# A change to a kernel

A Trainium2 kernel in raw Bass. Each change is traced through the code before it is run; then its result is given, and at the end why.

## The inputs

From the reference program:

~~~python
kernel_name = 'mk_adaln_ffn_d2_seqx_r4_6e4a70'
~~~

The reference program's inputs, by name, type and shape:

~~~text
x: float32 [64, 64, 256]
cond_512: float32 [64, 128]
L0_cond_weight: float32 [256, 256]
L0_cond_bias: float32 [256]
L0_cond_affine_w: float32 [256, 128]
L0_cond_affine_b: float32 [256]
L0_ffn_w1: float32 [1024, 256]
L0_ffn_conv_w: float32 [1024, 1, 3]
L0_ffn_conv_b: float32 [1024]
L0_ffn_w2: float32 [256, 1024]
L1_cond_W_dec: float32 [128, 7710]
L1_cond_b_dec: float32 [7710]
L1_cond_V: float32 [30, 256]
L1_ffn_W_fc: float32 [1024, 256]
L1_ffn_ln_w: float32 [1024]
L1_ffn_ln_b: float32 [1024]
L1_ffn_W_proj: float32 [256, 1024]
~~~

## The kernel

This version passes the check below. Parts that the changes do not touch are left out, as marked.

~~~python
from contextlib import ExitStack
import concourse.bass as bass
from concourse import mybir
F32 = mybir.dt.float32
F32R = mybir.dt.float32r
BF16 = mybir.dt.bfloat16
ALU = mybir.AluOpType
ACT = mybir.ActivationFunctionType
AX_X = mybir.AxisListType.X
P = 128
ROUND = 12582912.0
def adaln_ffn_program(
    nc: bass.Bass,
    x: bass.AP,
    x_t: bass.AP,
    cond_t: bass.AP,
    style_w: bass.AP,
    style_b: bass.AP,
    mod_w: bass.AP,
    mod_bias: bass.AP,
    w1_t: bass.AP,
    conv_w: bass.AP,
# ... lines 23 to 34 left out
):
    TOKENS, C = x.shape
    BATCHES = cond_t.shape[1]
    SEQ = TOKENS // BATCHES
    HID = w1_t.shape[2]
    RANK = dec_b.shape[2]
    CK = C // P
    HC = HID // P
    GT = 512
    GROUPS = TOKENS // GT
    GB = GT // SEQ
    TT = GT // P
    KP = 32
    WN = HID * C
    GAIN = float(P) ** -0.5
    POOL_MUL = 4
    DVE_MUL = HC - POOL_MUL
    with ExitStack() as ctx:
        def sb(name, shape, dt=F32):
            return ctx.enter_context(nc.sbuf_tensor(name, shape, dt))
        def pb(name, shape):
            return ctx.enter_context(nc.psum_tensor(name, shape, F32))
        def sem(name):
            return ctx.enter_context(nc.semaphore(name))
        xs = sb("xs", [P, GROUPS * TT * C])
        xs_t = xs[:, :].rearrange("p (g n) -> p g n", g=GROUPS)
        decw_s = xs[:, 0:RANK * C].rearrange("p (k c) -> p k c", k=RANK)
        cond_s = sb("cond_s", [P, BATCHES])
# ... lines 63 to 116 left out
        raw = {
            "w1": hid[:, 0:4, :].rearrange("p a b -> p (a b)"),
            "w2": hid[:, 4:8, :].rearrange("p a b -> p (a b)"),
            "fc": gelu[:, 1, 0:4, :].rearrange("p a b -> p (a b)"),
            "proj": gelu[:, 1, 4:8, :].rearrange("p a b -> p (a b)"),
        }
# ... lines 123 to 151 left out
        y_psum = sem("y_psum")
        y_scaled = sem("y_scaled")
        y_clipped = sem("y_clipped")
        y_maxed = sem("y_maxed")
# ... lines 156 to 173 left out
        hq_ready = sem("hq_ready")
        w2_psum = sem("w2_psum")
        x1_ready = sem("x1_ready")
        x1_kept = sem("x1_kept")
# ... lines 178 to 180 left out
        z_psum = sem("z_psum")
        z_biased = sem("z_biased")
        z_high = sem("z_high")
        z_split = sem("z_split")
# ... lines 185 to 193 left out
        def wait_past(eng, s, n):
            if not isinstance(n, int) or n > 0:
                eng.wait_ge(s, n)
        def num(g):
            j, s = g
            return s if isinstance(j, int) and j == 0 else 2 * j + s
        def half_of(g):
            j, s = g
            return s // 2 if isinstance(j, int) and j == 0 else j + s // 2
        def schedule(eng, step, first_loop=3):
            last_loop = first_loop + (GROUPS - 1 - first_loop) // 2 * 2
            first = first_loop % 2
            for i in range(-1, first_loop):
                step(0, i)
            with eng.Fori(first_loop // 2, last_loop // 2) as j:
                step(j, first)
                step(j, first + 1)
            for i in range(last_loop, GROUPS + 2):
                step(0, i)
        def stages(j, s):
            def at(d):
                if isinstance(j, int) and not 0 <= s + d < GROUPS:
                    return None
                return (j, s + d)
            return at(1), at(0), at(-1), at(-2)
        block = ctx.enter_context(nc.Block())
        @block.sync
        def _(sp):
            sp.dma_start(cond_s[:, :], cond_t).then_inc(ld_style, 16)
            sp.dma_start(stylew_s, style_w).then_inc(ld_style, 16)
            sp.dma_start(styleb_s[:, :], style_b).then_inc(ld_style, 16)
            sp.dma_start(modw_s[:, :, :], mod_w).then_inc(ld_mod, 16)
            sp.dma_start(bias_s[:, :], mod_bias.to_broadcast([P, C])).then_inc(ld_mod, 16)
            sp.dma_start(xt_in[:, 0, :, :], x_t[:, :, 0:GT]).then_inc(ld_xt[0], 16)
            sp.dma_start(raw["w1"], w1_t.rearrange("p a b -> p (a b)")).then_inc(ld_w["w1"], 16)
            sp.dma_start(raw["w2"], w2_t.rearrange("p a b -> p (a b)")).then_inc(ld_w["w2"], 16)
            sp.dma_start(convw_s[:, :, :], conv_w).then_inc(ld_conv, 16)
            sp.dma_start(convb_s[:, :], conv_b).then_inc(ld_conv, 16)
            sp.dma_start(xt_in[:, 1, :, :], x_t[:, :, GT:2 * GT]).then_inc(ld_xt[1], 16)
            sp.dma_start(decw_s, dec_w).then_inc(ld_dec, 16)
            sp.dma_start(decb_s[:, :, :], dec_b).then_inc(ld_dec, 16)
            sp.dma_start(declw_s, dec_last_w).then_inc(ld_dec, 16)
            sp.dma_start(declb_s[:, :], dec_last_b).then_inc(ld_dec, 16)
            sp.dma_start(raw["fc"], fc_t.rearrange("p a b -> p (a b)")).then_inc(ld_w["fc"], 16)
            sp.dma_start(raw["proj"], proj_t.rearrange("p a b -> p (a b)")).then_inc(ld_w["proj"], 16)
            sp.dma_start(v_s, v_t).then_inc(ld_ln, 16)
            sp.dma_start(lnw_s[:, :], ln_w).then_inc(ld_ln, 16)
            sp.dma_start(lnb_s[:, :], ln_b).then_inc(ld_ln, 16)
            sp.wait_ge(u_ready, 9)
            for g in range(GROUPS):
                sp.dma_start(xs_t[:, g, :].rearrange("p (t c) -> p t c", t=TT),
                             x[g * GT:(g + 1) * GT, :].rearrange("(t p) c -> p t c", p=P)).then_inc(ld_x, 16)
            def step(j, s):
                _, b, _, e = stages(j, s)
                if b is not None and not (isinstance(j, int) and s + 2 >= GROUPS):
                    g = num(b)
                    sp.wait_ge(xm_ready, CK * g + CK)
                    sp.dma_start(xt_in[:, s % 2, :, :], x_t[:, :, bass.ds(g * GT + 2 * GT, GT)])\
                      .then_inc(ld_xt[s % 2], 16)
                if e is not None:
                    g = num(e)
                    sp.wait_ge(out_ready, TT * g + TT)
                    sp.dma_start(out[bass.ds(g * GT, GT), :].rearrange("(t p) c -> p t c", p=P),
                                 xs[:, bass.ds(g * TT * C, TT * C)].rearrange("p (t c) -> p t c", t=TT))\
                      .then_inc(stored, 16)
            schedule(sp, step, first_loop=2)
            sp.wait_ge(stored, 16 * GROUPS)
        @block.gpsimd
        def _(pool):
# ... lines 263 to 270 left out
            def modulate(g):
# ... lines 272 to 282 left out
                nc.gpsimd.tensor_copy(
                    sel[:, :].rearrange("p (b t) -> p b t", b=GB),
                    ident2[:, bass.ds(n * GB, GB)].unsqueeze(2).broadcast_to([P, GB, SEQ])).then_inc(sel_ready, 1)
            def inverse_root(g, t):
                pool.wait_ge(ln_step, 4 * (TT * num(g) + t) + 4)
                nc.gpsimd.tensor_tensor(rstd[:, t:t + 1], ln_stat[:, 3, t:t + 1], minus_half[:, :], ALU.pow)\
                  .then_inc(rstd_ready, 1)
            def add_squares(g, chunks):
                n = num(g)
                total = square_sum[:, g[1] % 2, :]
                for c in chunks:
                    pool.wait_ge(square_done, HC * n + c + 1)
                    if c == 1:
                        wait_past(pool, proj_psum, TT * (n - 1))
                        nc.gpsimd.tensor_tensor(total, square[:, 0, :], square[:, 1, :], ALU.add)\
                          .then_inc(square_added, 1)
                    else:
                        pool.wait_ge(square_added, (HC - 1) * n + c - 1)
                        nc.gpsimd.tensor_tensor(total, total, square[:, c % 4, :], ALU.add)\
                          .then_inc(square_added, 1)
            def step(j, s):
                a, b, d, e = stages(j, s)
                if a is not None:
                    modulate(a)
                if d is not None:
                    n = num(d)
                    pool.wait_ge(l1_tables, 2)
                    for t in range(TT):
                        pool.wait_ge(x1_ready, TT * n + t + 1)
                        nc.gpsimd.tensor_tensor(xs[:, bass.ds(n * TT * C + t * C, C)], x1[:, t, :], lnb_proj[:, :],
                                                ALU.add).then_inc(x1_kept, 1)
                if e is not None:
                    inverse_root(e, 0)
                if d is not None:
                    add_squares(d, range(1, HC // 2))
                if e is not None:
                    inverse_root(e, 1)
                if b is not None:
                    n = num(b)
                    pool.wait_ge(scale_ready, n + 1)
                    for c in range(DVE_MUL, HC):
                        nc.gpsimd.tensor_tensor(hid[:, c, :], hid[:, c, :], scale_b[:, :], ALU.mult)\
                          .then_inc(mul_pool, 1)
                if e is not None:
                    inverse_root(e, 2)
                if d is not None:
                    add_squares(d, range(HC // 2, HC))
                if e is not None:
                    inverse_root(e, 3)
            schedule(pool, step)
        @block.scalar
        def _(act):
            act.wait_ge(setup_dve, 4)
            nc.scalar.activation(demod_b[:, 0, 0:C], demod_b[:, 1, 0:C], ACT.Sqrt).then_inc(setup_act, 1)
            for n, name in enumerate(raw):
                act.wait_ge(ld_w[name], 16)
                nc.scalar.activation(hq[:, 0:4, :].rearrange("p a b -> p (a b)"), raw[name], ACT.Abs,
                                     accum_out=wsum[:, n:n + 1]).then_inc(wsum_ready, 1)
                act.wait_ge(wsum_ready, n + 1)
            def centre_tap(n, c):
                act.wait_ge(h_psum, HC * n + c + 1)
                wait_past(act, hq_ready, HC // 2 * n)
                act.wait_ge(ld_conv, 32)
                nc.scalar.activation(hid[:, c, :], hbank[c % 4][:, :], ACT.Identity, bias=convb_s[:, c:c + 1],
                                     scale=convw_s[:, c, 1:2]).then_inc(tap1_done, 1)
            def silu(n, c):
                act.wait_ge(conv_done, HC * n + c + 1)
                nc.scalar.activation(hid[:, c, :], hid[:, c, :], ACT.Silu).then_inc(silu_done, 1)
            def take_demod(g, u):
                n = num(g)
                act.wait_ge(demod_psum, 2 * n + u + 1)
                wait_past(act, y_scaled, 2 * n)
                if isinstance(n, int) and n == 0:
                    act.wait_ge(setup_dve, 12)
                nc.scalar.activation(demod_b[:, u, :], gbank[0][:, :], ACT.Copy).then_inc(demod_ready, 1)
            def gelu_chunk(g, c):
                n, p = num(g), g[1] % 2
                act.wait_ge(f_psum, HC * n + c + 1)
                if c == 0:
                    act.wait_ge(l1_tables, 2)
                    wait_past(act, proj_psum, TT * (n - 1))
                nc.scalar.activation(gelu[:, p, c, :], hbank[c % 4][:, :], ACT.Gelu).then_inc(gelu_done, 1)
            def square_chunk(g, c):
                n, p = num(g), g[1] % 2
                act.wait_ge(gelu_done, HC * n + c + 1)
                if c >= 4:
                    act.wait_ge(square_added, (HC - 1) * n + max(c - 4, 1))
                else:
                    wait_past(act, square_added, (HC - 1) * n)
                nc.scalar.activation(square[:, c % 4, :], gelu[:, p, c, :], ACT.Square).then_inc(square_done, 1)
            def gelus(g, chunks):
                for c in chunks:
                    gelu_chunk(g, c)
                    if c > chunks[0]:
                        square_chunk(g, c - 1)
                square_chunk(g, chunks[-1])
            def step(j, s):
                a, b, d, e = stages(j, s)
                if b is not None:
                    n = num(b)
                    if isinstance(n, int) and n == 0:
                        act.wait_ge(wquant_step, 6)
                for c in range(HC):
                    if b is not None:
                        centre_tap(n, c)
                        if c >= 2:
                            silu(n, c - 2)
                    if c == 5 and d is not None:
                        m = num(d)
                        for k in range(CK):
                            act.wait_ge(x1t_psum, 2 * m + k + 1)
                            wait_past(act, z_psum, m)
                            nc.scalar.activation(x1_t[:, k, :], gbank[k][:, :], ACT.Copy).then_inc(x1t_ready, 1)
                if b is not None:
                    silu(n, HC - 2)
                    silu(n, HC - 1)
                if a is not None:
                    take_demod(a, 0)
                    take_demod(a, 1)
                if d is not None:
                    gelus(d, range(0, HC // 2))
                if b is not None:
                    act.wait_ge(u_copied, 9)
                    wait_past(act, z_psum, n)
                    for k in range(CK):
                        nc.scalar.activation(
                            u_g[:, k, :, :, :],
                            u_all[:, k, bass.ds(n * GB, GB), :].unsqueeze(2).broadcast_to([P, GB, P // KP, KP]),
                            ACT.Copy).then_inc(u_taken, 1)
                    act.wait_ge(scale_psum, n + 1)
                    wait_past(act, hq_ready, HC // 2 * n)
                    nc.scalar.activation(scale_b[:, :], gbank[0][:, :], ACT.Copy).then_inc(scale_ready, 1)
                if d is not None:
                    gelus(d, range(HC // 2, HC))
                if a is not None:
                    m = num(a)
                    for k in range(CK):
                        act.wait_ge(xqt_psum, 2 * m + k + 1)
                        wait_past(act, h_psum, HC * m)
                        nc.scalar.activation(xq_hi[:, k, :], gbank[k][:, :], ACT.Copy).then_inc(xq_hi_ready, 1)
            schedule(act, step)
        @block.vector
        def _(dve):
            dve.wait_ge(setup_pe, 1)
            for k in range(CK):
                nc.vector.tensor_scalar(style[:, k, :], hbank[0][:, k * BATCHES:(k + 1) * BATCHES], GAIN,
                                        styleb_s[:, k:k + 1], ALU.mult, ALU.add).then_inc(setup_dve, 1)
            style_sq = u_g[:, :, 0:2, :, :].rearrange("p k b q r -> p k (b q r)")[:, :, 0:2 * BATCHES]
            mod_sq = x1_t[:, :, 0:C]
            dve.wait_ge(ld_mod, 32)
            nc.vector.tensor_tensor(mod_sq, modw_s[:, :, :], modw_s[:, :, :], ALU.mult).then_inc(wscale_step, 1)
            dve.wait_ge(setup_dve, 2)
            nc.vector.tensor_tensor(style_sq[:, :, 0:BATCHES], style[:, :, :], style[:, :, :], ALU.mult)\
              .then_inc(wscale_step, 1)
            nc.vector.tensor_tensor(style_sq[:, :, BATCHES:2 * BATCHES], style[:, :, :], style[:, :, :], ALU.mult)\
              .then_inc(setup_dve, 1)
            dve.wait_ge(setup_pe, 2)
            ssum, root, t1, t2 = demod_b[:, 1, 0:C], demod_b[:, 0, 0:C], demod_b[:, 1, C:2 * C], demod_b[:, 0, C:2 * C]
            nc.vector.tensor_scalar(ssum, hbank[1][:, 0:C], 1e-8, None, ALU.add).then_inc(setup_dve, 1)
            dve.wait_ge(consts_ready, 6)
            nc.vector.tensor_tensor(ident2[:, :], ident[:, 0:BATCHES], ident[:, BATCHES:2 * BATCHES], ALU.add)\
              .then_inc(setup_dve, 1)
            dve.wait_ge(setup_act, 1)
            nc.vector.reciprocal(t1, root).then_inc(setup_dve, 1)
            dve.wait_ge(setup_dve, 6)
            nc.vector.tensor_tensor(t1, t1, ssum, ALU.mult).then_inc(setup_dve, 1)
            dve.wait_ge(setup_dve, 7)
            nc.vector.tensor_tensor(t1, t1, root, ALU.add).then_inc(setup_dve, 1)
# ... lines 451 to 464 left out
            def weight_scale(n):
                done = 5 + 4 * n
                dve.wait_ge(wtotal_ready, n + 1)
                nc.vector.tensor_scalar(wstat[:, n, 0:1], hbank[2 + n % 2][:, 0:1], 1.0 / WN, None, ALU.mult)\
                  .then_inc(wscale_step, 1)
                dve.wait_ge(wscale_step, done + 1)
                if n < 2:
                    nc.vector.tensor_scalar(wstat[:, n, 1:2], wstat[:, n, 0:1], 1e-5, None, ALU.max)\
                      .then_inc(wscale_step, 1)
                else:
                    nc.vector.tensor_scalar(wstat[:, n, 1:2], wstat[:, n, 0:1], 1e-6, None, ALU.add)\
                      .then_inc(wscale_step, 1)
                dve.wait_ge(wscale_step, done + 2)
                nc.vector.reciprocal(wstat[:, n, 2:3], wstat[:, n, 1:2]).then_inc(wscale_step, 1)
                dve.wait_ge(wscale_step, done + 3)
                nc.vector.reciprocal(wstat[:, n, 3:4], wstat[:, n, 2:3]).then_inc(wscale_step, 1)
                dve.wait_ge(wscale_step, done + 4)
            def ternary(n, name, to):
                w = raw[name]
                nc.vector.tensor_scalar(w, w, wstat[:, n, 2:3], ROUND, ALU.mult, ALU.add).then_inc(wquant_step, 1)
                dve.wait_ge(wquant_step, 3 * n + 1)
                nc.vector.tensor_scalar(w, w, -ROUND, 1.0, ALU.add, ALU.min).then_inc(wquant_step, 1)
                dve.wait_ge(wquant_step, 3 * n + 2)
                nc.vector.tensor_scalar(to, w, -1.0, None, ALU.max).then_inc(wquant_step, 1)
            def l1_setup():
# ... lines 490 to 504 left out
                weight_scale(2)
                ternary(2, "fc", raw["fc"])
                weight_scale(3)
                ternary(3, "proj", raw["proj"])
# ... lines 509 to 525 left out
                nc.vector.tensor_copy(lnb_proj[:, :], hbank[3][:, C:2 * C]).then_inc(l1_tables, 1)
            def demodulate(g, u):
                n = num(g)
                dve.wait_ge(y_psum, 2 * n + u + 1)
                dve.wait_ge(demod_ready, 2 * n + u + 1)
                wait_past(dve, xqt_psum, 2 * n)
                nc.vector.tensor_tensor(y[:, 2 * u:2 * u + 2, :].rearrange("p t c -> p (t c)"), gbank[1][:, :],
                                        demod_b[:, u, :], ALU.mult).then_inc(y_scaled, 1)
            def clip(g):
                n = num(g)
                dve.wait_ge(y_scaled, 2 * n + 2)
                nc.vector.tensor_scalar(y[:, :, :], y[:, :, :], 256.0, -256.0, ALU.min, ALU.max)\
                  .then_inc(y_clipped, 1)
                dve.wait_ge(y_clipped, n + 1)
                nc.vector.tensor_reduce(y_stat[:, 0, :], y[:, :, :], AX_X, ALU.max,
                                        apply_absolute_value=True).then_inc(y_maxed, 1)
# ... lines 542 to 563 left out
            def low_parts(g):
                n = num(g)
                for k in range(CK):
                    dve.wait_ge(xq_hi_ready, 2 * n + k + 1)
                    wait_past(dve, h_psum, HC * n)
                    nc.vector.tensor_tensor(xq_lo[:, k, :], gbank[k][:, :], xq_hi[:, k, :].bitcast(F32),
                                            ALU.subtract).then_inc(xq_lo_ready, 1)
            def tap0(n, c):
                dve.wait_ge(tap1_done, HC * n + c + 1)
                h = hbank[c % 4][:, :].rearrange("p (b t) -> p b t", b=GB)
                o = hid[:, c, :].rearrange("p (b t) -> p b t", b=GB)
                nc.vector.scalar_tensor_tensor(out=o[:, :, 1:SEQ], in0=h[:, :, 0:SEQ - 1], scalar=convw_s[:, c, 0:1],
                                               in1=o[:, :, 1:SEQ], op0=ALU.mult, op1=ALU.add).then_inc(tap0_done, 1)
            def tap2(n, c):
                dve.wait_ge(tap0_done, HC * n + c + 1)
                h = hbank[c % 4][:, :].rearrange("p (b t) -> p b t", b=GB)
                o = hid[:, c, :].rearrange("p (b t) -> p b t", b=GB)
                nc.vector.scalar_tensor_tensor(out=o[:, :, 0:SEQ - 1], in0=h[:, :, 1:SEQ], scalar=convw_s[:, c, 2:3],
                                               in1=o[:, :, 0:SEQ - 1], op0=ALU.mult, op1=ALU.add)\
                  .then_inc(conv_done, 1)
            def hidden_max(g):
                n = num(g)
                dve.wait_ge(silu_done, HC * n + HC)
                wait_past(dve, max_t_psum, n)
                nc.vector.tensor_reduce(hid_max[:, :], hid[:, :, :].rearrange("p c t -> p t c"), AX_X, ALU.max,
                                        apply_absolute_value=True).then_inc(hid_maxed, 1)
            def hidden_scale(g):
                n = num(g)
                dve.wait_ge(max_t_psum, n + 1)
                wait_past(dve, scale_psum, n)
                nc.vector.tensor_reduce(h_stat[:, 0, :], gbank[0][:, :].rearrange("p (t q) -> p t q", t=TT), AX_X,
                                        ALU.max).then_inc(h_scale, 1)
                dve.wait_ge(h_scale, 6 * n + 1)
                nc.vector.tensor_scalar(h_stat[:, 1, :], h_stat[:, 0, :], 1e-5, None, ALU.max).then_inc(h_scale, 1)
                dve.wait_ge(h_scale, 6 * n + 2)
                nc.vector.reciprocal(h_stat[:, 2, :], h_stat[:, 1, :]).then_inc(h_scale, 1)
                dve.wait_ge(h_scale, 6 * n + 3)
                nc.vector.tensor_scalar(h_stat[:, 3, :], h_stat[:, 2, :], 127.0, None, ALU.mult).then_inc(h_scale, 1)
                dve.wait_ge(h_scale, 6 * n + 4)
                nc.vector.reciprocal(h_stat[:, 4, :], h_stat[:, 3, :]).then_inc(h_scale, 1)
                dve.wait_ge(h_scale, 6 * n + 5)
                nc.vector.tensor_scalar(h_back[:, :], h_stat[:, 4, :], wstat[:, 1, 3:4], None, ALU.mult)\
                  .then_inc(h_scale, 1)
            def hidden_quantise(g):
                n = num(g)
                def rounded(c):
                    if c < DVE_MUL:
                        dve.wait_ge(mul_dve, DVE_MUL // 2 * n + c // 2 + 1)
                    else:
                        dve.wait_ge(mul_pool, POOL_MUL * n + c - DVE_MUL + 2)
                    nc.vector.tensor_scalar(hq[:, c:c + 2, :], hid[:, c:c + 2, :], ROUND, -ROUND, ALU.add, ALU.add)\
                      .then_inc(hq_ready, 1)
                dve.wait_ge(scale_ready, n + 1)
                wait_past(dve, w2_psum, 2 * n)
                for c in range(0, DVE_MUL, 2):
                    nc.vector.tensor_tensor(hid[:, c:c + 2, :], hid[:, c:c + 2, :],
                                            scale_b[:, :].unsqueeze(1).broadcast_to([P, 2, GT]), ALU.mult)\
                      .then_inc(mul_dve, 1)
                for c in range(0, HC, 2):
                    rounded(c)
            def residual(g):
                n = num(g)
                dve.wait_ge(h_scale, 6 * n + 6)
                dve.wait_ge(ld_x, 16 * GROUPS)
                for t in range(TT):
                    dve.wait_ge(w2_psum, 2 * n + t // 2 + 1)
                    wait_past(dve, x1t_psum, 2 * n)
                    wait_past(dve, x1_kept, TT * n)
                    nc.vector.scalar_tensor_tensor(
                        out=x1[:, t, :], in0=gbank[t // 2][:, (t % 2) * C:(t % 2 + 1) * C], scalar=h_back[:, t:t + 1],
                        in1=xs[:, bass.ds(n * TT * C + t * C, C)], op0=ALU.mult, op1=ALU.add).then_inc(x1_ready, 1)
            def split_z(g, part):
                n = num(g)
                if part == 0:
                    dve.wait_ge(z_psum, n + 1)
                    dve.wait_ge(u_copied, 9)
                    nc.vector.tensor_tensor(z[:, :].rearrange("p (b t) -> p b t", b=GB),
                                            gbank[1][:, :].rearrange("p (b t) -> p b t", b=GB),
                                            u_last[:, bass.ds(n * GB, GB)].unsqueeze(2).broadcast_to([P, GB, SEQ]),
                                            ALU.add).then_inc(z_biased, 1)
                if part == 1:
                    dve.wait_ge(z_biased, n + 1)
                    wait_past(dve, f_psum, HC * n)
                    nc.vector.tensor_copy(z_parts[:, :], z[:, :]).then_inc(z_high, 1)
                if part == 2:
                    dve.wait_ge(z_high, n + 1)
                    nc.vector.tensor_tensor(z_parts[64:128, :], z[64:128, :], z_parts[64:128, :].bitcast(F32),
                                            ALU.subtract).then_inc(z_split, 1)
            def ln_tile(g, t):
                n = num(g)
                at = 4 * TT * n + 4 * t
                pj = pbank[t % 2]
                dve.wait_ge(proj_psum, TT * n + t + 1)
                nc.vector.tensor_scalar(ln_stat[:, 0, t:t + 1], pj[:, C:C + 1], -1.0 / HID, None, ALU.mult)\
                  .then_inc(ln_step, 1)
                dve.wait_ge(ln_step, at + 1)
                nc.vector.tensor_tensor(ln_stat[:, 1, t:t + 1], ln_stat[:, 0, t:t + 1], ln_stat[:, 0, t:t + 1],
                                        ALU.mult).then_inc(ln_step, 1)
                wait_past(dve, out_ready, TT * n + max(t - 1, 0))
                dve.wait_ge(ln_step, at + 2)
                nc.vector.scalar_tensor_tensor(out=ln_stat[:, 2, t:t + 1], in0=pj[:, C + 1:C + 2], scalar=1.0 / HID,
                                               in1=ln_stat[:, 1, t:t + 1], op0=ALU.mult, op1=ALU.subtract)\
                  .then_inc(ln_step, 1)
                dve.wait_ge(ln_step, at + 3)
                nc.vector.tensor_scalar(ln_stat[:, 3, t:t + 1], ln_stat[:, 2, t:t + 1], 0.0, 1e-5, ALU.max, ALU.add)\
                  .then_inc(ln_step, 1)
                nc.vector.scalar_tensor_tensor(out=centred[:, t % 2, :], in0=wst_colsum[:, :],
                                               scalar=ln_stat[:, 0, t:t + 1], in1=pj[:, 0:C], op0=ALU.mult,
                                               op1=ALU.add).then_inc(proj_centred, 1)
            def finish_tile(g, t):
                n = num(g)
                dve.wait_ge(rstd_ready, TT * n + t + 1)
                dve.wait_ge(proj_centred, TT * n + t + 1)
                dve.wait_ge(x1_kept, TT * n + t + 1)
                xo = xs[:, bass.ds(n * TT * C + t * C, C)]
                nc.vector.scalar_tensor_tensor(out=xo, in0=centred[:, t % 2, :], scalar=rstd[:, t:t + 1], in1=xo,
                                               op0=ALU.mult, op1=ALU.add).then_inc(out_ready, 1)
            def step(j, s):
                a, b, d, e = stages(j, s)
                if isinstance(j, int) and s == 0:
                    l1_setup()
                if b is not None:
                    tap0(num(b), 0)
                for c in range(HC):
                    if b is not None:
                        if c + 1 < HC:
                            tap0(num(b), c + 1)
                        tap2(num(b), c)
                    if d is not None and c == 2:
                        residual(d)
                    if d is not None and 5 <= c:
                        split_z(d, c - 5)
                if e is not None:
                    ln_tile(e, 0)
                if a is not None:
                    demodulate(a, 0)
                if b is not None:
                    hidden_max(b)
                if a is not None:
                    demodulate(a, 1)
                if e is not None:
                    finish_tile(e, 0)
                if a is not None:
                    clip(a)
                if b is not None:
                    hidden_scale(b)
                if a is not None:
                    quantise(a)
                if e is not None:
                    ln_tile(e, 1)
                if b is not None:
                    hidden_quantise(b)
                if e is not None:
                    finish_tile(e, 1)
                    ln_tile(e, 2)
                if a is not None:
                    low_parts(a)
                if e is not None:
                    finish_tile(e, 2)
                    ln_tile(e, 3)
                if e is not None:
                    finish_tile(e, 3)
            weight_scale(0)
            ternary(0, "w1", w1q[:, :, :].rearrange("p a b -> p (a b)"))
            weight_scale(1)
            ternary(1, "w2", w2q[:, :, :].rearrange("p a b -> p (a b)"))
            schedule(dve, step)
        @block.tensor
        def _(pe):
            pe.wait_ge(ld_style, 48)
            for k in range(CK):
                mm = nc.tensor.matmul(hbank[0][:, k * BATCHES:(k + 1) * BATCHES], stylew_s[:, k * P:(k + 1) * P],
                                      cond_s[:, :], start=True, stop=True)
            mm.then_inc(setup_pe, 1)
            pe.wait_ge(setup_dve, 3)
            pe.wait_ge(wscale_step, 2)
            style_sq = u_g[:, :, 0:2, :, :].rearrange("p k b q r -> p k (b q r)")[:, :, 0:2 * BATCHES]
            for k in range(CK):
                mm = nc.tensor.matmul(
                    hbank[1][:, 0:C],
                    style_sq[:, k, :],
                    x1_t[:, k, 0:C], start=(k == 0), stop=(k == CK - 1))
            mm.then_inc(setup_pe, 1)
            def weight_total(n):
                pe.wait_ge(wsum_ready, n + 1)
                pe.wait_ge(consts_ready, 6)
                if n >= 2:
                    pe.wait_ge(wscale_step, 5 + 4 * (n - 2) + 1)
                nc.tensor.matmul(hbank[2 + n % 2][:, 0:1], ones[:, :], wsum[:, n:n + 1], start=True, stop=True)\
                  .then_inc(wtotal_ready, 1)
            def l1_setup():
                pe.wait_ge(ld_dec, 64)
                unit = 0
                for k in range(CK):
                    for r in range(0, RANK, 8):
                        m = min(8, RANK - r)
                        if unit >= 2:
                            pe.wait_ge(u_copied, unit - 1)
                        for q in range(m):
                            mm = nc.tensor.matmul(hbank[unit % 2][:, q * BATCHES:(q + 1) * BATCHES],
                                                  decw_s[:, r + q, k * P:(k + 1) * P], cond_s[:, :],
                                                  start=True, stop=True)
                        mm.then_inc(u_ready, 1)
                        unit += 1
                nc.tensor.matmul(gbank[1][:, 0:BATCHES], declw_s, cond_s[:, :], start=True, stop=True)\
                  .then_inc(u_ready, 1)
                weight_total(2)
                weight_total(3)
                pe.wait_ge(ld_ln, 48)
                pe.wait_ge(wquant_step, 9)
                fc = raw["fc"].rearrange("p (k n) -> p k n", k=CK)
                for m in range(2):
                    for k in range(CK):
                        mm = nc.tensor.matmul(pbank[m][:, :], v_s[:, k, :], fc[:, k, m * 512:(m + 1) * 512],
                                              start=(k == 0), stop=(k == CK - 1))
                    mm.then_inc(g_ready, 1)
                pe.wait_ge(wquant_step, 12 + HC)
                for c in range(HC):
                    nc.tensor.matmul(hbank[3][:, 0:C], ones[:, :], wst[:, c, 0:C], start=(c == 0), stop=(c == HC - 1))
                for c in range(HC):
                    mm = nc.tensor.matmul(hbank[3][:, C:2 * C], lnb_s[:, c:c + 1].broadcast_to([P, P]),
                                          raw["proj"][:, c * C:(c + 1) * C], start=(c == 0), stop=(c == HC - 1))
                mm.then_inc(lnsum_ready, 1)
            def modulated(g, u):
                n = num(g)
                pe.wait_ge(sel_ready, n + 1)
                if isinstance(n, int) and n == 0:
                    pe.wait_ge(setup_dve, 12)
                if u == 0:
                    wait_past(pe, x1t_ready, 2 * (n - 1))
                    wait_past(pe, xq_lo_ready, 2 * n)
                else:
                    pe.wait_ge(demod_ready, 2 * n + 1)
                for h in range(2):
                    t = 2 * u + h
                    pick = sel[:, t * P:(t + 1) * P]
                    mm = nc.tensor.matmul(gbank[0][:, h * C:(h + 1) * C], pick, demod_parts[:, :],
                                          start=True, stop=True)
                mm.then_inc(demod_psum, 1)
                pe.wait_ge(xm_ready, CK * n + CK)
                if u == 0:
                    wait_past(pe, x1t_ready, 2 * (n - 1))
                    wait_past(pe, xq_lo_ready, 2 * n)
                    wait_past(pe, z_biased, n - 1)
                else:
                    pe.wait_ge(y_scaled, 2 * n + 1)
                for h in range(2):
                    t = 2 * u + h
                    pick = sel[:, t * P:(t + 1) * P]
                    o = gbank[1][:, h * C:(h + 1) * C]
                    for k in range(CK):
                        nc.tensor.matmul(o, xm[:, k, t * P:(t + 1) * P], modw_s[:, k, :], start=(k == 0),
                                         stop=False)
                    mm = nc.tensor.matmul(o, pick, bias_parts[:, :], start=False, stop=True)
                mm.then_inc(y_psum, 1)
            def transpose_xq(g):
                n = num(g)
                pe.wait_ge(xq_ready, TT * n + TT)
                for k in range(CK):
                    if k == 0:
                        wait_past(pe, demod_ready, 2 * n + 2)
                        wait_past(pe, scale_ready, n)
                    else:
                        pe.wait_ge(y_scaled, 2 * n + 2)
                    for t in range(TT):
                        mm = nc.tensor.transpose(gbank[k][:, t * P:(t + 1) * P], y[:, t, k * P:(k + 1) * P],
                                                 ident[:, :])
                    mm.then_inc(xqt_psum, 1)
            def hidden(g, c, after_gelu):
                n = num(g)
                if c == 0:
                    pe.wait_ge(xq_lo_ready, 2 * n + 2)
                    if isinstance(n, int) and n == 0:
                        pe.wait_ge(wquant_step, 3)
                        pe.wait_ge(l1_tables, 2)
                if c >= 4:
                    pe.wait_ge(conv_done, HC * n + c - 3)
                else:
                    wait_past(pe, conv_done, HC * (n - 1) + c + 5)
                    if after_gelu:
                        wait_past(pe, gelu_done, HC * (n - 2) + c + 5)
                parts = [(q, k) for q in (xq_hi, xq_lo) for k in range(CK)]
                for m, (q, k) in enumerate(parts):
                    mm = nc.tensor.matmul(hbank[c % 4][:, :], w1q[:, k, c * P:(c + 1) * P], q[:, k, :],
                                          start=(m == 0), stop=(m == len(parts) - 1))
                mm.then_inc(h_psum, 1)
            def transpose_max(g):
                n = num(g)
                pe.wait_ge(hid_maxed, n + 1)
                wait_past(pe, demod_ready, 2 * (n + 1) + 2 if not isinstance(n, int) or n + 1 < GROUPS else 0)
                wait_past(pe, xq_lo_ready, 2 * n + 2)
                wait_past(pe, x1t_ready, 2 * n)
                for t in range(TT):
                    mm = nc.tensor.transpose(gbank[0][:, t * P:(t + 1) * P], hid_max[:, t * P:(t + 1) * P],
                                             ident[:, :])
                mm.then_inc(max_t_psum, 1)
            def spread_scale(g):
                n = num(g)
                pe.wait_ge(h_scale, 6 * n + 4)
                for t in range(TT):
                    mm = nc.tensor.matmul(gbank[0][:, t * P:(t + 1) * P], h_stat[:, 3, t:t + 1].broadcast_to([P, P]),
                                          ident[:, :], start=True, stop=True)
                mm.then_inc(scale_psum, 1)
            def second(g, u):
                n = num(g)
                if u == 0:
                    if isinstance(n, int) and n == 0:
                        pe.wait_ge(wquant_step, 6)
                    pe.wait_ge(hq_ready, HC // 2 * (n + 1))
                    pe.wait_ge(scale_ready, n + 1)
                    wait_past(pe, z_biased, n)
                    if not isinstance(n, int) or n + 1 < GROUPS:
                        pe.wait_ge(xq_lo_ready, 2 * (n + 1) + 2)
                for h in range(2):
                    t = 2 * u + h
                    for c in range(HC):
                        mm = nc.tensor.matmul(gbank[u][:, h * C:(h + 1) * C], hq[:, c, t * P:(t + 1) * P],
                                              w2q[:, c, :], start=(c == 0), stop=(c == HC - 1))
                mm.then_inc(w2_psum, 1)
            def transpose_x1(g):
                n = num(g)
                pe.wait_ge(x1_ready, TT * n + TT)
                for k in range(CK):
                    for t in range(TT):
                        mm = nc.tensor.transpose(gbank[k][:, t * P:(t + 1) * P], x1[:, t, k * P:(k + 1) * P],
                                                 ident[:, :])
                    mm.then_inc(x1t_psum, 1)
            def low_rank(g):
                n = num(g)
                pe.wait_ge(x1t_ready, 2 * n + 2)
                pe.wait_ge(u_taken, 2 * n + 2)
                for b in range(GB):
                    for k in range(CK):
                        mm = nc.tensor.matmul(gbank[1][:, b * SEQ:(b + 1) * SEQ],
                                              u_g[:, k, b, :, :].rearrange("p q r -> p (q r)"),
                                              x1_t[:, k, b * SEQ:(b + 1) * SEQ], start=(k == 0), stop=(k == CK - 1))
                mm.then_inc(z_psum, 1)
            def fc(g, chunks, after_conv):
                n = num(g)
                if isinstance(n, int) and n == 0:
                    pe.wait_ge(wquant_step, 12 + HC + 6)
                for c in chunks:
                    if c == 0:
                        pe.wait_ge(z_split, n + 1)
                    if c >= 4:
                        pe.wait_ge(gelu_done, HC * n + c - 3)
                    elif after_conv:
                        pe.wait_ge(conv_done, HC * (n + 1) + c + 5)
                    else:
                        wait_past(pe, gelu_done, HC * (n - 1) + c + 5)
                        wait_past(pe, conv_done, HC * n + c + 5)
                    nc.tensor.matmul(hbank[c % 4][:, :], g_parts[:, c * P:(c + 1) * P], z_parts[:, :], start=True,
                                     stop=True).then_inc(f_psum, 1)
            def project(g, t, chunks):
                n, p = num(g), g[1] % 2
                pj = pbank[t % 2]
                for c in chunks:
                    if c == 0:
                        pe.wait_ge(gelu_done, HC * n + HC)
                        if isinstance(n, int) and n == 0 and t == 0:
                            pe.wait_ge(wquant_step, 12 + HC + 6)
                        wait_past(pe, proj_centred, TT * n + max(t - 1, 0))
                        wait_past(pe, ln_step, 4 * (TT * n + max(t - 1, 0)))
                    nc.tensor.matmul(pj[:, 0:C + 1], gelu[:, p, c, t * P:(t + 1) * P], wst[:, c, :],
                                     start=(c == 0), stop=(c == HC - 1))
                if HC - 1 in chunks:
                    pe.wait_ge(square_added, (HC - 1) * n + HC - 1)
                    nc.tensor.matmul(pj[:, C + 1:C + 2], square_sum[:, p, t * P:(t + 1) * P], ones[:, 0:1], start=True,
                                     stop=True).then_inc(proj_psum, 1)
            def step(j, s):
                a, b, d, e = stages(j, s)
                if isinstance(j, int) and s == 0:
                    l1_setup()
                for c in range(HC):
                    if b is not None:
                        hidden(b, c, not isinstance(j, int) or s >= 2)
                    if d is not None and c < 2:
                        second(d, c)
                    if e is not None:
                        project(e, 0, [c])
                    if d is not None and c == 3:
                        transpose_x1(d)
                    if d is not None and c == 5:
                        low_rank(d)
                if a is not None:
                    modulated(a, 0)
                    modulated(a, 1)
                if e is not None:
                    project(e, 1, range(0, 4))
                if d is not None:
                    fc(d, range(0, 4), b is not None)
                if e is not None:
                    project(e, 1, range(4, HC))
                if b is not None:
                    transpose_max(b)
                if e is not None:
                    project(e, 2, range(0, 3))
                if b is not None:
                    spread_scale(b)
                for c in range(4, HC):
                    if d is not None:
                        fc(d, [c], b is not None)
                    if e is not None:
                        project(e, 2, [c - 1] if c < HC - 1 else [c - 1, c])
                if a is not None:
                    transpose_xq(a)
                if e is not None:
                    project(e, 3, range(HC))
            weight_total(0)
            weight_total(1)
            schedule(pe, step)
def _layout(i):
    import numpy as np
    def rows(a):
        a = np.asarray(a)
        return np.ascontiguousarray(a.reshape(a.shape[0] // 128, 128, -1).transpose(1, 0, 2))
    x = np.asarray(i["x"])
    b, s, c = x.shape
    x = np.ascontiguousarray(x.reshape(b * s, c))
    rank = i["L1_cond_V"].shape[0]
    dec_w = np.asarray(i["L1_cond_W_dec"]).reshape(-1, c + 1, rank)
    dec_b = np.asarray(i["L1_cond_b_dec"]).reshape(c + 1, rank)
    def quarters(a):
        a = np.asarray(a)
        padded = np.zeros((*a.shape[:-1], 32), a.dtype)
        padded[..., :rank] = a
        return np.ascontiguousarray(np.tile(padded, (1,) * (a.ndim - 1) + (4,)))
    def column(a):
        return np.ascontiguousarray(np.asarray(a).reshape(-1, 128).T)
    return {
        "x": x,
        "x_t": rows(x.T),
        "cond_t": np.ascontiguousarray(np.asarray(i["cond_512"]).T),
        "style_w": np.ascontiguousarray(np.asarray(i["L0_cond_affine_w"]).T),
        "style_b": column(i["L0_cond_affine_b"]),
# ... lines 999 to 1014 left out
def kernel(**inputs):
# ... lines 1016 to 1021 left out
    for name, a in _layout(inputs).items():
        arrays[f"in_{name}"] = a
        args[name] = nc.dram_tensor(f"in_{name}", a.shape, _mybir.dt.from_np(a.dtype), kind="ExternalInput").ap()
    shape = _np.asarray(inputs["x"]).shape
    args["out"] = nc.dram_tensor("out", (shape[0] * shape[1], shape[2]), F32, kind="ExternalOutput").ap()
# ... lines 1027 to 1030 left out
~~~

## The check

Each version is built for the chip and then run in the instruction-level simulator with its race detector on. The run must end, and the outputs must be finite and agree with the reference within bounds. A version can fail by a data race, a semaphore race, a deadlock, NaN or inf, wrong values, a read of memory that it has not written, or a refusal by the build. The simulator fills memory that was never written with NaN and refuses most reads of bytes that still belong to an earlier tile.

## Change 1, to the kernel above

~~~diff
--- before.py
+++ after.py
@@ -313,10 +313,6 @@
                                                 ALU.add).then_inc(x1_kept, 1)
                 if e is not None:
                     inverse_root(e, 0)
-                if d is not None:
-                    add_squares(d, range(1, HC // 2))
-                if e is not None:
-                    inverse_root(e, 1)
                 if b is not None:
                     n = num(b)
                     pool.wait_ge(scale_ready, n + 1)
@@ -324,11 +320,17 @@
                         nc.gpsimd.tensor_tensor(hid[:, c, :], hid[:, c, :], scale_b[:, :], ALU.mult)\
                           .then_inc(mul_pool, 1)
                 if e is not None:
+                    inverse_root(e, 1)
+                if d is not None:
+                    add_squares(d, range(1, 3))
+                if e is not None:
                     inverse_root(e, 2)
                 if d is not None:
-                    add_squares(d, range(HC // 2, HC))
+                    add_squares(d, range(3, HC - 2))
                 if e is not None:
                     inverse_root(e, 3)
+                if d is not None:
+                    add_squares(d, range(HC - 2, HC))
             schedule(pool, step)
         @block.scalar
         def _(act):
@@ -387,7 +389,9 @@
                         centre_tap(n, c)
                         if c >= 2:
                             silu(n, c - 2)
-                    if c == 5 and d is not None:
+                    if c == 5 and a is not None:
+                        take_demod(a, 0)
+                    if c == 3 and d is not None:
                         m = num(d)
                         for k in range(CK):
                             act.wait_ge(x1t_psum, 2 * m + k + 1)
@@ -397,10 +401,7 @@
                     silu(n, HC - 2)
                     silu(n, HC - 1)
                 if a is not None:
-                    take_demod(a, 0)
                     take_demod(a, 1)
-                if d is not None:
-                    gelus(d, range(0, HC // 2))
                 if b is not None:
                     act.wait_ge(u_copied, 9)
                     wait_past(act, z_psum, n)
@@ -413,13 +414,15 @@
                     wait_past(act, hq_ready, HC // 2 * n)
                     nc.scalar.activation(scale_b[:, :], gbank[0][:, :], ACT.Copy).then_inc(scale_ready, 1)
                 if d is not None:
-                    gelus(d, range(HC // 2, HC))
+                    gelus(d, range(0, HC // 2))
                 if a is not None:
                     m = num(a)
                     for k in range(CK):
                         act.wait_ge(xqt_psum, 2 * m + k + 1)
                         wait_past(act, h_psum, HC * m)
                         nc.scalar.activation(xq_hi[:, k, :], gbank[k][:, :], ACT.Copy).then_inc(xq_hi_ready, 1)
+                if d is not None:
+                    gelus(d, range(HC // 2, HC))
             schedule(act, step)
         @block.vector
         def _(dve):
@@ -621,12 +624,12 @@
                       .then_inc(mul_dve, 1)
                 for c in range(0, HC, 2):
                     rounded(c)
-            def residual(g):
+            def residual(g, u):
                 n = num(g)
                 dve.wait_ge(h_scale, 6 * n + 6)
                 dve.wait_ge(ld_x, 16 * GROUPS)
-                for t in range(TT):
-                    dve.wait_ge(w2_psum, 2 * n + t // 2 + 1)
+                for t in range(2 * u, 2 * u + 2):
+                    dve.wait_ge(w2_psum, 2 * n + u + 1)
                     wait_past(dve, x1t_psum, 2 * n)
                     wait_past(dve, x1_kept, TT * n)
                     nc.vector.scalar_tensor_tensor(
@@ -689,39 +692,36 @@
                         if c + 1 < HC:
                             tap0(num(b), c + 1)
                         tap2(num(b), c)
-                    if d is not None and c == 2:
-                        residual(d)
-                    if d is not None and 5 <= c:
-                        split_z(d, c - 5)
-                if e is not None:
-                    ln_tile(e, 0)
+                    if c < 2 and d is not None:
+                        residual(d, c)
+                    if c == 5 and a is not None:
+                        demodulate(a, 0)
                 if a is not None:
-                    demodulate(a, 0)
+                    demodulate(a, 1)
                 if b is not None:
                     hidden_max(b)
-                if a is not None:
-                    demodulate(a, 1)
-                if e is not None:
-                    finish_tile(e, 0)
-                if a is not None:
-                    clip(a)
+                if d is not None:
+                    for part in range(3):
+                        split_z(d, part)
                 if b is not None:
                     hidden_scale(b)
                 if a is not None:
+                    clip(a)
                     quantise(a)
                 if e is not None:
-                    ln_tile(e, 1)
+                    ln_tile(e, 0)
                 if b is not None:
                     hidden_quantise(b)
                 if e is not None:
-                    finish_tile(e, 1)
-                    ln_tile(e, 2)
+                    finish_tile(e, 0)
+                    ln_tile(e, 1)
                 if a is not None:
                     low_parts(a)
                 if e is not None:
+                    finish_tile(e, 1)
+                    ln_tile(e, 2)
                     finish_tile(e, 2)
                     ln_tile(e, 3)
-                if e is not None:
                     finish_tile(e, 3)
             weight_scale(0)
             ternary(0, "w1", w1q[:, :, :].rearrange("p a b -> p (a b)"))
@@ -804,7 +804,6 @@
                 if u == 0:
                     wait_past(pe, x1t_ready, 2 * (n - 1))
                     wait_past(pe, xq_lo_ready, 2 * n)
-                    wait_past(pe, z_biased, n - 1)
                 else:
                     pe.wait_ge(y_scaled, 2 * n + 1)
                 for h in range(2):
@@ -825,6 +824,7 @@
                         wait_past(pe, scale_ready, n)
                     else:
                         pe.wait_ge(y_scaled, 2 * n + 2)
+                        wait_past(pe, z_biased, n - 1)
                     for t in range(TT):
                         mm = nc.tensor.transpose(gbank[k][:, t * P:(t + 1) * P], y[:, t, k * P:(k + 1) * P],
                                                  ident[:, :])
@@ -892,6 +892,8 @@
                 n = num(g)
                 pe.wait_ge(x1t_ready, 2 * n + 2)
                 pe.wait_ge(u_taken, 2 * n + 2)
+                if not isinstance(n, int) or n + 2 < GROUPS:
+                    pe.wait_ge(y_scaled, 2 * (n + 2) + 2)
                 for b in range(GB):
                     for k in range(CK):
                         mm = nc.tensor.matmul(gbank[1][:, b * SEQ:(b + 1) * SEQ],
@@ -934,41 +936,44 @@
                 a, b, d, e = stages(j, s)
                 if isinstance(j, int) and s == 0:
                     l1_setup()
+                place = [0]
+                def fill(n):
+                    if e is not None:
+                        for m in range(place[0], place[0] + n):
+                            project(e, m // HC, [m % HC])
+                    place[0] += n
                 for c in range(HC):
                     if b is not None:
                         hidden(b, c, not isinstance(j, int) or s >= 2)
-                    if d is not None and c < 2:
+                    if c < 2 and d is not None:
                         second(d, c)
-                    if e is not None:
-                        project(e, 0, [c])
-                    if d is not None and c == 3:
+                    if c == 3 and d is not None:
                         transpose_x1(d)
-                    if d is not None and c == 5:
-                        low_rank(d)
+                    if c in (4, 6):
+                        fill(1)
+                    if c == 5 and a is not None:
+                        modulated(a, 0)
                 if a is not None:
-                    modulated(a, 0)
                     modulated(a, 1)
-                if e is not None:
-                    project(e, 1, range(0, 4))
+                fill(3)
                 if d is not None:
-                    fc(d, range(0, 4), b is not None)
-                if e is not None:
-                    project(e, 1, range(4, HC))
+                    low_rank(d)
                 if b is not None:
                     transpose_max(b)
-                if e is not None:
-                    project(e, 2, range(0, 3))
+                fill(4)
                 if b is not None:
                     spread_scale(b)
+                for c in range(4):
+                    if d is not None:
+                        fc(d, [c], b is not None)
+                    fill(2)
+                if a is not None:
+                    transpose_xq(a)
                 for c in range(4, HC):
                     if d is not None:
                         fc(d, [c], b is not None)
-                    if e is not None:
-                        project(e, 2, [c - 1] if c < HC - 1 else [c - 1, c])
-                if a is not None:
-                    transpose_xq(a)
-                if e is not None:
-                    project(e, 3, range(HC))
+                    fill(2)
+                fill(TT * HC - place[0])
             weight_total(0)
             weight_total(1)
             schedule(pe, step)
~~~

### Trace

**Step 1. The hunks.** Notation: step i has a=i+1, b=i, d=i-1, e=i-2.
- Pool: the `mul_pool` block moves before `inverse_root(e,1)`. `add_squares(d)` is split 1-2, 3-5, 6-7, the last after `inverse_root(e,3)`. Touches square, square_sum, rstd.
- ACT: `take_demod(a,0)` goes to c==5 and the x1_t copies to c==3. Gelus 0-3 follow scale_b; gelus 4-7 follow xq_hi.
- DVE: `residual(d,u)` at c=0,1; `demodulate(a,0)` at c==5; `split_z` after `hidden_max`; the LN tiles are reordered.
- PE: `z_biased` wait moves from `modulated` to `transpose_xq` k=1. `low_rank` gains a `y_scaled` wait and moves after `modulated(a,1)`. Projections are emitted by `fill`.

**Step 2. fill arithmetic.** c=4 and c=6 give 1 each, then 3, then 4: 9. Four pairs give 17, four more 25, then 32-25=7, so m runs 0..31. `project(e, m // HC, [m % HC])` gives t=0..3, and the square matmul comes with m=7,15,23,31. With e None only place moves. Each accumulation group has its pbank to itself until c=7; the column C+1 matmul with start=True follows the end of the sum, so clearing bits loses nothing.

**Step 3. gbank[0].** PE writers in order: second u0, x1 transpose k0, demod u0, demod u1, max transpose, scale spread, xq transpose k0.
- x1 transpose waits `x1_ready` 4n+4, so both residual halves have read.
- Demod u0 waits `x1t_ready` 2(n-1), n=i+1, which is 2i: group i-1's two copies.
- Demod u1 waits `demod_ready` 2n+1; max waits `2 * (n + 1) + 2`, the second copy.
- Spread waits `h_scale` 6n+4, after the max read; xq k0 waits `scale_ready` n=i+1, group i's read.
- Next second waits `xq_lo_ready` 2(n+1)+2. Every reader is covered.

**Step 4. gbank[1] without the old z_biased wait.** Can modulated's y write hit an unread z? z of group i-2 was read before the previous step's xq transpose, and `xq_lo_ready` 2n covers that transpose's readers. Group i-1's z is now written later. `low_rank` waits `y_scaled, 2 * (n + 2) + 2` with n=i-1: for i=3, 2·4+2=10, both halves of group 4. Then xq k1 waits `z_biased` n-1=i, which is group i-1. At i=0 it skips, with no z yet. In the tail, n+2≥GROUPS skips the y wait, and the last reader of the bank is the x1_t copy, waited by `x1t_ready` 2n+2. At step GROUPS, second waits `z_biased` n=GROUPS-1, covering group GROUPS-2. Closed.

**Step 5. Loop range.** The dynamic loop's largest step is at most GROUPS-2, so a≤GROUPS-1 and the unconditional dynamic `y_scaled` wait can always be met. In the static prologue n is an int and the guard applies.

**Step 6. Early half of a step, deadlock.** At DVE c=0, tap0(1) needs hidden 1, after second(d,0), whose waits belong to the previous step. residual(d,0) then has its psum. At c=1 tap0(2) needs hidden 2, after second(d,1). PE's x1 transpose after hidden 3 needs residual(d,1), which depends only on those. ACT at c==3 does centre_tap 3, silu 1 (tap2(1)), then the copies; hidden 4 follows the transpose. At c==5 PE runs modulated(a,0) after hidden 5 (tap2(1) done); its x1t wait was met at ACT c==3. ACT takes demod 0, then centre_tap 6; DVE's tap0(6) needs that, and then demodulate(a,0) follows. PE modulated(a,1) needs those only. No cycle.

**Step 7. Middle.** ACT does take_demod(a,1), then waits `z_psum` n for u_g. PE reaches low_rank after fill(3) and needs demodulate(a,1), fed by that take_demod. u_taken 2n+2 was given one step earlier. hidden_max precedes split_z on DVE and needs only silus, which ACT does first. PE transpose_max, fill (m=5..8), spread. m=7 needs `square_added` 7n+7 of group e, the prior step's Pool tail; m=8 needs only the previous group's LN. Fine.

**Step 8. Late half.** m=16 (t=2) falls after fc 3 and waits `proj_centred` 4n+1, ln_tile(e,0). DVE reaches it after hidden_scale and quantise, and its own psum m=7 is done. Pool inverse_root(e,0) precedes the mul block; ln_tile(e,0) precedes hidden_quantise, which needs `mul_pool`. ln_tile(e,1) needs m=15, issued before transpose_xq. low_parts needs xq_hi, which ACT issues after gelus 0-3; these need fc 0-3, with only conv_done and z_split behind them. Does square 3 wait on a later add? `wait_past(act, square_added, (HC - 1) * n)` is the previous group. Does fc 7 wait on a late gelu? It waits `gelu_done` 8n+4, chunk 3, already before xq_hi. Closed.

**Step 9. Squares against Pool.** Square 4 and 5 need 7n+1, square 6 needs 7n+2: adds 1 and 2, which come after inverse_root(e,1), satisfied by ln_tile(e,1) before low_parts. Square 7 needs 7n+3, add 3, after inverse_root(e,2). That needs ln_tile(e,2): psum m=23, issued after fc 7, and `proj_centred` already met. Add 5 needs square 5, free. Adds 6-7 follow inverse_root(e,3), whose ln_tile(e,3) needs m=31, while project t=3 needs only ln_tile(e,1). No add of group d is needed by e's work. Slots: square 4 overwrites slot 0 only after add 1; square 7 overwrites slot 3 after add 3. Closed.

**Step 10. SBUF reuse.** y: demodulate waits `xqt_psum` 2n. demod_b: `y_scaled` 2n. x1_t: `z_psum` m. z_parts: `f_psum` 8n. h_back: residual(d) is issued before hidden_scale(b) on the same engine, and between them `split_z(d, 1)` waits for `z_biased`, an increment of a later DVE instruction than residual(d); its producer is waited. centred alternates, and ln t+2 waits for the `out_ready` of finish t. ln_stat[3] is reread by Pool before finish releases, through `rstd_ready`. square_sum alternates, with `proj_psum` 4(n-1). x1: `x1t_psum` 2n and `x1_kept` 4n.

**Step 11. hbank and edges.** fc c<4 waits conv_done 8(n+1)+c+5, hidden b's chunk c+4 consumed. Next step's hidden waits gelu_done 8(n-2)+c+5, the later gelus. For s=1 no fc has run yet. Step -1 runs only a's parts in matching order. Step GROUPS+1 runs only e: project t=2 waits ln 0 and t=3 waits ln 1, DVE and Pool alternate. The l1_setup write of gbank[1] precedes modulated(1) as before, behind hidden's `l1_tables` wait; its other lines, and modulate and quantise, are partly left out and not judged.

**Step 12. Weighing.** No fault was met. Operands are unchanged in kind, and no new buffer appears. The riskiest access is low_rank's write of gbank[1] after group a's y, closed by `pe.wait_ge(y_scaled, 2 * (n + 2) + 2)`, with the xq transpose closed by the moved `z_biased` wait. The residual risk is in the omitted lines. The forecast is a pass.

Verdict before the run: it passes the check (chance of passing: 90 in 100).

### Result

The version passed the check.

## Why change 1 passed

A near version deadlocked:

~~~text
DeadlockException: Deadlock detected!
simulate(): machine quiescent with 47 timeline(s) still parked — deadlock:
  core 0 I-1837: parked on SemWait { wait: SyncWait { sync_type: semaphore, id: 141, ant_name: Some("tap1_done"), wait_mode: sem_ge_imm, wait_value: Some(15), wait_reg: None }, receive_overhead_ns: 7 }
  core 0 I-215: parked on SemWait { wait: SyncWait { sync_type: semaphore, id: 149, ant_name: Some("scale_ready"), wait_mode: sem_ge_imm, wait_value: Some(2), wait_reg: None }, receive_overhead_ns: 35 }
[cut]
~~~

From that version to this one:

~~~diff
--- before.py
+++ after.py
@@ -805,5 +805,4 @@
                     wait_past(pe, x1t_ready, 2 * (n - 1))
                     wait_past(pe, xq_lo_ready, 2 * n)
-                    wait_past(pe, z_biased, n - 1)
                 else:
                     pe.wait_ge(y_scaled, 2 * n + 1)
@@ -826,4 +825,5 @@
                     else:
                         pe.wait_ge(y_scaled, 2 * n + 2)
+                        wait_past(pe, z_biased, n - 1)
                     for t in range(TT):
                         mm = nc.tensor.transpose(gbank[k][:, t * P:(t + 1) * P], y[:, t, k * P:(k + 1) * P],
@@ -893,4 +893,6 @@
                 pe.wait_ge(x1t_ready, 2 * n + 2)
                 pe.wait_ge(u_taken, 2 * n + 2)
+                if not isinstance(n, int) or n + 2 < GROUPS:
+                    pe.wait_ge(y_scaled, 2 * (n + 2) + 2)
                 for b in range(GB):
                     for k in range(CK):
~~~

The easiest place to break is the order of PE writes to `gbank[1]`. In step i the PE now issues `modulated(a, 0)` and `modulated(a, 1)` before `low_rank(d)`, with a = i+1 and d = i-1. The near version kept `wait_past(pe, z_biased, n - 1)` inside `modulated`. With n = i+1 that demands `z_biased` i, whose last increment is `split_z(d, 0)`, which needs `low_rank(d)`, later in the same PE stream. At i = 1 the PE waits for `z_biased` 1 before it can issue `hidden` chunk 6.

The message fits: `tap1_done` 15 is 8·1+6+1, the `tap0` wait for group 1 chunk 6, and `scale_ready` 2 is a wait for the scale of group 1. The printed part does not show the PE's own wait, but the code gives the cycle.

Here `modulated` has no such wait. Two others carry the bank order in its new direction. `pe.wait_ge(y_scaled, 2 * (n + 2) + 2)` holds `low_rank(d)` until both halves of group a's y are read. `wait_past(pe, z_biased, n - 1)` in `transpose_xq` at k = 1 holds the overwrite of z, and by then `low_rank(d)` is already issued. Dropping the first would leave the read of y's second half, in `demodulate(a, 1)`, unordered against `low_rank(d)` (not run). The second may be implied already: on the DVE `split_z(d, 1)`, which waits for `z_biased`, precedes `quantise(a)`, and the PE waits for `xq_ready` before the transposes; the lines of `quantise` are left out, so this is inferred. The deciding rule comes from the code: an engine must not wait on a count that its own later instruction feeds.

On a chip. No chip run of this version is shown, and a pass in the simulator leaves that open.

The trace in hindsight. The forecast was right. Step 4 decided it: it saw that group i-1's z is now written later and closed both directions of the `gbank[1]` reuse, with 2·4+2 = 10 for i = 3 correct. Steps 6 to 9 support it by walking the queues for cycles; the fill counts (9, 17, 25, 32) and m = 15, 16, 23 recount correctly. Step 4 did not say that the old wait, left in place, would have stopped the PE on its own later `low_rank`; the near run shows that. Steps 11 and 12 left the omitted lines of `l1_setup`, `modulate` and `quantise` unjudged; the pass settles that doubt for the simulator.

To carry over. When a producer is moved behind another writer of the same PSUM bank on one engine, check each wait between them: a wait for the moved producer's consumer must not stay ahead of the producer but move behind it, and a wait for the other writer's reader must be added before it, each unless other waits already imply it.
